# A change to a kernel

A Trainium2 kernel in raw Bass. Each change is traced through the code before it is run; then its result is given, and at the end why.

## The inputs

The reference program's inputs, by name, type and shape:

~~~text
x: float32 [3125, 48]
src: int32 [100000]
dst: int32 [100000]
edge_attr_16: float32 [100000, 16]
edge_type_8: int32 [100000]
edge_weight1: float32 [100000, 1]
L1_gnn_weight1: float32 [8, 48, 48]
L1_gnn_weight2: float32 [8, 48, 48]
L1_gnn_bias1: float32 [48]
L1_gnn_bias2: float32 [48]
L2_gnn_lap_coefs: float32 [11]
L2_gnn_mf_weights: float32 [1, 11, 1]
L3_gnn_W1: float32 [112, 128]
L3_gnn_b1: float32 [128]
L3_gnn_W2: float32 [128, 128]
L3_gnn_b2: float32 [128]
L3_gnn_W3: float32 [128, 48]
L3_gnn_b3: float32 [48]
~~~

## The kernel

This version passes the check below. Parts that the changes do not touch are left out, as marked.

~~~python
from contextlib import ExitStack
import math
import concourse.bass as bass
from concourse import mybir
ALU = mybir.AluOpType
ACT = mybir.ActivationFunctionType
AX = mybir.AxisListType
F32 = mybir.dt.float32
BF16 = mybir.dt.bfloat16
F16 = mybir.dt.float16
I32 = mybir.dt.int32
U32 = mybir.dt.uint32
P = 128
N, D = 3125, 48
E = 100000
NT = -(-N // P)
NP = NT * P
NREM = N - (NT - 1) * P
RE = 1024
RP = -(-E // RE)
RREM = E - (RP - 1) * RE
RB = (RP - 1) // 16 * 16
HE = 256
NH = RP * RE // HE
NC = 2 * NH
UNR = 28
STEP = 4
RING = 8
NS = NH // 2
NG = NH // 2
WINS = (10, 18)
WIN = max(WINS)
QS = WIN + 2
LASTBASE = NP - WIN
SC = 280
NPART = 4
SH = SC // NPART
QB = N // NT
RG = 4
NBK = NT * (8 // RG)
ST = SC + NBK + 6
SG = ST // 4
UG = (NC - SC) // 4
BODY = UG // 6
HALVES = (3, 3, 2, 3, 3, 2)
EARLIER = (0, 3, 6, 8, 11, 14)
PADC = ST - SC
NCX = NC + PADC
PAIRB = -(-NBK // 2)
WU, WT = 48, 144
BIGRANK = 49152.0
SROWS = [(0, 112), (112, 224), (224, ST)]
HOOKED = 5
HB = 4
ROUND = 8388608.0
ADJ = NT * NP
HP = P // 2
BLANK = 2 * NT
NW = BLANK + 1
REL = 8
HID = 128
# ... lines 62 to 67 stand in the diff
def jacobi():
    a = b = 1.0
    an, cn = [(a + b + 2.0) / 2.0], [0.0]
    for n in range(2, K + 1):
        nab = 2 * n + a + b
        an.append(nab * (nab - 1) * (nab - 2) / (2 * n * (nab - n) * (nab - 2)))
        cn.append(-(2 * (n + a - 1) * (n + b - 1) * nab) / (2 * n * (nab - n) * (nab - 2)))
    norm = []
    for i in range(K + 1):
        t1 = math.pow(2.0, a + b + 1) / (2 * i + a + b + 1)
        t2 = math.exp(math.lgamma(i + a + 1) - math.lgamma(i + a + b + 1))
        t3 = math.exp(math.lgamma(i + b + 1) - math.lgamma(i + 1))
        norm.append(math.sqrt(t1 * t2 * t3))
    return an, cn, norm
class Count:
    def __init__(self, eng, sem):
        self.eng, self.sem, self.n, self.base = eng, sem, 0, 0
    def did(self, instruction):
        self.n += 1
        instruction.then_inc(self.sem, 1)
    def all(self):
        self.eng.wait_ge(self.sem, self.base + self.n)
    def do(self, instruction):
        self.did(instruction)
        self.all()
def gnn(nc, x_d, src_d, dst_d, ea_d, et_d, ew_d, w1_d, w2_d, b1_d, b2_d, lap_d, mf_d,
        m1_d, mb1_d, m2_d, mb2_d, m3_d, mb3_d, out_d):
    ctx = ExitStack()
    with ctx:
        def sb(name, shape, dt):
            return ctx.enter_context(nc.sbuf_tensor(name, shape, dt))
        def sem(name):
            return ctx.enter_context(nc.semaphore(name))
        msg_table = nc.dram_tensor("msg_table", (NP * REL, D), F32, kind="Internal").ap()
        node_table = nc.dram_tensor("node_table", (NP, D), F32, kind="Internal").ap()
        rec_table = nc.dram_tensor("rec_table", (ST * P, 2), F32, kind="Internal").ap()
        src_rows = nc.dram_tensor("src_rows", (ST, P), BF16, kind="Internal").ap()
        rel_save = nc.dram_tensor("rel_save", (P, NC), F32, kind="Internal").ap()
        idx_save = nc.dram_tensor("idx_save", (P, NC), U32, kind="Internal").ap()
        rel_rows = nc.dram_tensor("rel_rows", (NC, P), BF16, kind="Internal").ap()
        adj = sb("adj", [P, ADJ], F16)
        scr = sb("scr", [P, 6744], F32)
        x = sb("x", [P, NT * D], F32)
        rel_b = sb("rel_b", [P, NCX], F32)
        norm_c = sb("norm_c", [P, NCX], F32)
        idx_msg = sb("idx_msg", [P, NCX], U32)
        idx_src = sb("idx_src", [P, NC], U32)
        iota_all = sb("iota_all", [P, NT * sum(WINS)], F16)
        iota_win = [iota_all[:, NT * WINS[1]:], iota_all[:, 0:NT * WINS[1]]]
        iota_256 = sb("iota_256", [P, 256], F16)
        iota_p = sb("iota_p", [P, 1], F32)
        ident = sb("ident", [P, P], F32)
        identh = sb("identh", [P, P], F16)
        identh2 = sb("identh2", [P, P], F16)
        onesh = sb("onesh", [P, 2], F16)
# ... lines 123 to 128 left out
        dinv_in = sb("dinv_in", [P, NT], F32)
        cnt_in = sb("cnt_in", [P, NT], F32)
        rec = sb("rec", [P, 3 * K + 1], F32)
        small = sb("small", [P, 64], F32)
        smi = sb("smi", [P, 16], I32)
        psum = ctx.enter_context(nc.psum_tensor("psum", [P, 8, 512], F32))
        psum_h = psum[:, :, :].bitcast(F16)
# ... lines 136 to 147 left out
        r_h = scr[:, 3 * NC:3 * NC + NH].bitcast(F16)
        iota_rep = scr[:, 3 * NC + NH:3 * NC + NH + P].bitcast(F16)
        QH = scr[:, 3 * NC + NH + P:3 * NC + NH + P + SC // 2].bitcast(F16)
# ... lines 151 to 229 left out
        s_xp = sem("s_xp")
        s_prop = sem("s_prop")
        s_bank = sem("s_bank")
# ... lines 233 to 255 left out
        CMP = side[0:NBK, 0:ST // 2].bitcast(F16)
# ... lines 257 to 274 left out
        PD = place(NW * 3 * HID // 2).bitcast(BF16)
# ... lines 276 to 282 left out
        MS = place(2 * 6 * D).bitcast(BF16).rearrange("p (s t j f) -> p s t j f", s=2, t=4, j=3)
# ... lines 284 to 311 left out
        s_gath = [sem(f"s_gath{k}") for k in range(4)]
        s_woh = sem("s_woh")
        s_seg = sem("s_seg")
        s_acc = sem("s_acc")
        s_shift = sem("s_shift")
        s_coef = sem("s_coef")
        s_lap = sem("s_lap")
        s_lapin = sem("s_lapin")
        s_coefb = sem("s_coefb")
        v_l2 = sem("v_l2")
        s_w3in = sem("s_w3in")
        s_node = sem("s_node")
        s_ht3 = sem("s_ht3")
        s_htc3 = sem("s_htc3")
        s_pd = sem("s_pd")
        s_pdc = sem("s_pdc")
        s_clamp = sem("s_clamp")
        s_relt = sem("s_relt")
        s_reltc = sem("s_reltc")
        s_relst = sem("s_relst")
        s_idx3 = sem("s_idx3")
        s_in3 = [sem(f"s_in3{k}") for k in range(4)]
        s_ef = [sem(f"s_ef{k}") for k in range(4)]
        s_rel3 = [sem(f"s_rel3{k}") for k in range(4)]
        s_t3 = sem("s_t3")
        s_gt = sem("s_gt")
        s_oht = sem("s_oht")
        s_z1 = sem("s_z1")
        s_r1 = sem("s_r1")
        s_z2 = sem("s_z2")
        s_r2 = sem("s_r2")
        s_w3 = sem("s_w3")
        s_msg = sem("s_msg")
        s_ohf = sem("s_ohf")
        s_seg3 = sem("s_seg3")
        s_acc3 = sem("s_acc3")
        s_shift3 = sem("s_shift3")
        v_mlp = sem("v_mlp")
        s_pdhi = sem("s_pdhi")
        s_pdr = sem("s_pdr")
        s_pdmid = sem("s_pdmid")
        s_mark = sem("s_mark")
        AN, CN, NORM = jacobi()
        block = ctx.enter_context(nc.Block())
        CH = [(q, m, min(8, NT - m)) for q in range(NT) for m in range(q, NT, 8)]
        LOWER = []
        for q, m, c in CH:
            LOWER.append((LOWER[-1] if LOWER else 0) + (m + c - 1 > q))
# ... lines 360 to 366 stand in the diff
        TR = scr[:, 6144:6144 + TPB * D].rearrange("p (q f) -> p q f", f=D)
        Z2, R2S = (scr[:, 1800 + k * 3 * TPB * D:1800 + (k + 1) * 3 * TPB * D].rearrange("p (q f) -> p q f", f=D) for k in range(2))
        BANKS = [(b * TPB, min(NT, (b + 1) * TPB)) for b in range(NB)]
        o = 4 * NC
        OHQ = scr[:, o:o + RING * NT * WIN // 2].bitcast(F16).rearrange("p (s c) -> p s c", s=RING)
        o += RING * NT * WIN // 2
        OHR = scr[:, o:o + 2 * HB * P // 2].bitcast(F16).rearrange("p (s r h c) -> p s r h c", s=2, r=P, h=2)
        o += 2 * HB * P // 2
        iota_r = iota_rep.rearrange("p (r c) -> p r c", r=P).unsqueeze(2).broadcast_to((P, P, 2, HB // 2))
        DCOL = scr[:, o:o + SC]
        RANK = scr[:, o + SC:o + 3 * SC].rearrange("p (s c) -> p s c", s=2)
        TRI = scr[:, o + 3 * SC:o + 3 * SC + P // 2].bitcast(F16)
        SPLIT = ST // 2
        FREC = ((0, SPLIT, rel_b[:, 0:ST].rearrange("p (c t) -> p c t", t=2)),
                (SPLIT, SC, norm_c[:, 0:2 * (SC - SPLIT)].rearrange("p (c t) -> p c t", t=2)))
        GAP = scr[0:1, 4 * NC:4 * NC + NH]
        NULL = x[:, 0:2 * ST]
        BR = x[:, 0:2 * SC].bitcast(F16).rearrange("p (s e c) -> p s e c", s=2, e=2)
        STEPW = x[0:SH, 672:672 + (2 * NPART - 1) * SH // 2].bitcast(F16)
        TOT = x[0:SH, 918:918 + NPART * NBK // 2].bitcast(F16)
        FLOOR = RANK[0:NBK, 0, :]
        OFF = x[0:NBK, 840:840 + SC]
        LO = x[0:NBK, 560:560 + SC // 2].bitcast(F16)
        HI = x[0:NBK, 700:700 + SC // 2].bitcast(F16)
        MSGC, SRCC = idx_msg[:, PADC:ST].bitcast(I32), idx_src[:, 0:SC].bitcast(I32)
        COUNT, BEGIN, BEGINP = small[0:NBK, 60:61], small[0:NBK, 61:62], small[0:NBK, 62:63]
        COUNTH = stat[0:NBK, 0:1].bitcast(F16)[:, 0:1]
        def cut(start, n):
            return slice(start, start + n) if isinstance(start, int) else bass.ds(start, n)
        PEEL = 54
        BEFORE = [j * len(CH) // (PEEL - 4) for j in range(PEEL - 3)]
        ROWDONE = [max(n for n, c in enumerate(CH) if c[0] == m) for m in range(NT)]
        COUNTED = [[] for _ in range(PEEL)]
        for m in range(NT):
            j = next(j for j in range(3, PEEL, 2) if BEFORE[min(j - 1, PEEL - 4)] > ROWDONE[m] and len(COUNTED[j]) < 2)
            COUNTED[j].append(m)
        def st(k, n=1):
            return stat[:, k * NT:(k + n) * NT]
        def bc(a, n=D):
            return a.unsqueeze(2).broadcast_to((a.shape[0], a.shape[1], n))
        @block.sync
        def _(sp):
            sp.wait_ge(s_fill, 4)
            for dst, src in ((dst_i, dst_d), (src_i, src_d), (typ_i, et_d), (nrm_f, ew_d.rearrange("e o -> (e o)"))):
                sp.dma_start(dst[0:RB, :], src[0:RB * RE].rearrange("(p c) -> p c", c=RE)).then_inc(s_in, 16)
                sp.dma_start(dst[RB:RP - 1, :], src[RB * RE:(RP - 1) * RE].rearrange("(p c) -> p c", c=RE)).then_inc(s_in, 16)
                sp.dma_start(dst[RP - 1:RP, 0:RREM], src[(RP - 1) * RE:E].rearrange("(p c) -> p c", c=RREM)).then_inc(s_in, 16)
            sp.wait_ge(s_null, 2)
# ... lines 415 to 435 left out
            sp.dma_start(small[0:1, 0:K + 1], lap_d.rearrange("(o k) -> o k", o=1)).then_inc(s_lapin, 16)
            sp.dma_start(small[0:1, 16:16 + K + 1], mf_d.rearrange("o k e -> o (k e)")).then_inc(s_lapin, 16)
# ... lines 438 to 455 left out
            sp.wait_ge(s_prop, (2 + K) * NB)
# ... lines 457 to 502 left out
        def _(pool):
            L = Count(pool, p_seq)
# ... lines 505 to 526 left out
            L.did(nc.gpsimd.memset(TRI, 1.0))
            L.do(nc.gpsimd.memset(STEPW, 1.0))
            L.did(nc.gpsimd.affine_select(out=TRI, in_=TRI, compare_op=ALU.is_gt, fill=0.0, base=0, pattern=[[1, P]], channel_multiplier=-1))
            L.did(nc.gpsimd.affine_select(out=STEPW, in_=STEPW, compare_op=ALU.is_gt, fill=0.0, base=-(NPART - 1) * SH, pattern=[[1, (2 * NPART - 1) * SH]], channel_multiplier=-1))
            L.do(nc.gpsimd.iota(CMP, pattern=[[1, ST]], base=0, channel_multiplier=0, allow_small_or_imprecise_dtypes=True))
            L.do(nc.gpsimd.affine_select(out=TRI, in_=TRI, compare_op=ALU.not_equal, fill=BIGRANK, base=0, pattern=[[-1, P]], channel_multiplier=1))
# ... lines 533 to 539 left out
            for n in range(K):
                nc.gpsimd.memset(rec[:, n:n + 1], 2.0 * AN[n]).then_inc(s_const, 1)
                nc.gpsimd.memset(rec[:, K + n:K + n + 1], CN[n]).then_inc(s_const, 1)
            for n in range(K + 1):
                nc.gpsimd.memset(rec[0:1, 2 * K + n:2 * K + n + 1], 1.0 / NORM[n]).then_inc(s_const, 1)
# ... lines 545 to 592 left out
        def _(pe):
# ... lines 594 to 666 left out
                        between(i * UNR + k)
                    pe.wait_ge(s_oh, h + k + 2)
                    for j in range(2):
                        last = nc.tensor.matmul(psum[:, 4 + k % 4, 0:NT * WINS[k % 2]], lhsT=OHR[:, k // (HB // 2) % 2, :, k % 2, j],
                                                rhs=OHQ[:, (2 * k + j) % RING, 0:NT * WINS[k % 2]], start=(j == 0), stop=False)
                    last.then_inc(s_used, 1)
                    if k == 0:
                        pe.load(pe_base[0], base_row[0:1, cut(i * UNR, STEP)])
                    b = pe.snap(pe_base[k // STEP % 2][k % STEP], min_val=0, max_val=LASTBASE)
                    pe.wait_ge(s_land, g + (k + 1))
                    nc.tensor.matmul(psum[:, 4 + k % 4, 0:NT * WINS[k % 2]], lhsT=identh2[:, :],
                                     rhs=adj3[:, :, bass.ds(b, WINS[k % 2])], start=False, stop=True).then_inc(s_built, 1)
                    if k % STEP == 1 and k + STEP < UNR:
                        pe.load(pe_base[(k // STEP + 1) % 2], base_row[0:1, cut(i * UNR + (k - 1 + STEP), STEP)])
            for i in range(HOOKED):
                steps(i, i * UNR, True)
            first = pe.alloc_register("pe_first")
            pe.reg_mov(first, HOOKED)
            with pe.Fori(0, most // WIN + 1) as p:
                with pe.Fori(pe.snap(first, min_val=0, max_val=HOOKED), NH // UNR) as i:
                    steps(i, pe.snap(p * NH + i * UNR), False)
                pe.reg_mov(first, 0)
            def transpose_pairs(turn, n, q, m0, c):
                ring = len(PAIRS[turn])
                if n >= ring:
                    pe.wait_ge(s_tx, turn * len(CH) + n - ring + 1)
                    pe.wait_ge(s_ty, turn * LOWER[-1] + LOWER[n - ring])
                bank = PAIRS[turn][n % ring]
                for j in range(c):
                    last = nc.tensor.transpose(psum_h[:, bank, j * P:(j + 1) * P], adj_blk[:, q, m0 + j, :], identh[:, :])
                for j in range(c):
                    if m0 + j > q:
                        last = nc.tensor.transpose(psum_h[:, bank + 1, j * P:(j + 1) * P], adj_blk[:, m0 + j, q, :], identh[:, :])
                last.then_inc(s_tp, 1)
            def degrees(m0, m1):
                for m in range(m0, m1):
                    for q in range(NT):
                        last = nc.tensor.matmul(psum[:, 0, m:m + 1], lhsT=adj_blk[:, q, m, :], rhs=onesh[:, 0:1], start=(q == 0), stop=(q == NT - 1))
                if m1 == NT:
                    last.then_inc(s_deg, 1)
            def propagate(parts, before):
                for b, (m0, m1) in enumerate(BANKS):
                    if b > 5:
                        pe.wait_ge(s_bank, before + (b - 4))
                    elif 0 < b < 4 and not (isinstance(before, int) and before == 0):
                        pe.wait_ge(s_bank, before + (b - 3))
                    if b == 0:
                        for c, (q0, q1) in enumerate(BANKS):
# ... lines 715 to 726 stand in the diff
            for n, chunk in enumerate(CH):
                transpose_pairs(0, n, *chunk)
            pe.wait_ge(s_tx, len(CH))
            pe.wait_ge(s_ty, LOWER[-1])
            degrees(0, NT)
            pe.wait_ge(s_degread, 1)
            for n in range(2):
                propagate(XP[n], n * NB)
            pe.wait_ge(s_bank, 2 * NB)
            def features(c, src, ready, bank):
                m0, m1 = HCH[c]
                for j in range(m1 - m0):
                    last = nc.tensor.transpose(psum[0:D, bank, j * P:(j + 1) * P], src[:, m0 + j, :], ident[:, :])
                last.then_inc(ready, 1)
            pe.wait_ge(s_w, 16 * 6)
            pe.wait_ge(s_h, 1)
            features(0, H, s_ht, 1)
            for c, (m0, m1) in enumerate(HCH):
                w = (m1 - m0) * P
                pe.wait_ge(s_htc, c + 1)
                for r in range(4):
                    nc.tensor.matmul(psum[:, 2 + r, 0:w], lhsT=W1R[:, r, :], rhs=HT[:, c % 2, 0:w], start=True, stop=True).then_inc(s_h1, 1)
                if c + 1 < len(HCH):
                    features(c + 1, H, s_ht, 1)
                pe.wait_ge(s_h1r, 4 * c + 4)
                for j in range(m1 - m0):
                    q = m0 + j
                    if q >= 2:
                        pe.wait_ge(s_h2c, q - 1)
                    for r in range(4):
                        last = nc.tensor.matmul(psum[:, 6 + q % 2, r * 96:(r + 1) * 96], lhsT=H1T[:, r, j * P:(j + 1) * P], rhs=W2R[:, r, :], start=True, stop=True)
                    last.then_inc(s_h2, 1)
            pe.wait_ge(s_back, 48)
            pe.wait_ge(s_h1r, 4 * len(HCH))
            pe.wait_ge(s_mw, 1)
            pe.wait_ge(s_cmp, 1)
            for f in range(2):
                for k, (j0, j1) in enumerate(SROWS):
                    nc.tensor.transpose(psum[:, 2 + f, j0:j1], BACK[k][0:j1 - j0, f:256:2], ident[0:j1 - j0, 0:j1 - j0])
            for k, (j0, j1) in enumerate(SROWS):
                m = j1 - j0
                nc.tensor.matmul(psum[:, 4, j0:j1], lhsT=MW[0:m, 2 * k:2 * k + 1].broadcast_to((m, P)), rhs=ident[0:m, 0:m], start=True, stop=True)
                nc.tensor.matmul(psum[0:1, 5, j0:j1], lhsT=MW[0:m, 2 * k + 1:2 * k + 2], rhs=ident[0:m, 0:m], start=True, stop=True)
            for k in range(2):
                nc.tensor.matmul(psum[:, 1, k * RP:(k + 1) * RP], lhsT=small[0:RP, 44 + k:45 + k].broadcast_to((RP, P)), rhs=ident[0:RP, 0:RP], start=True, stop=True)
            nc.tensor.matmul(psum[0:1, 0, 0:ST], lhsT=onesh[0:NBK, 0:1], rhs=CMP, start=True, stop=True).then_inc(s_scol, 1)
            pe.wait_ge(s_h2c, NT)
            pe.sem_inc(s_seg, 3)
            pe.wait_ge(s_most1, 1)
            pe.sem_inc(s_gg, 4)
            def in_degrees(m):
                pe.wait_ge(s_tx, len(CH) + ROWDONE[m] + 1)
                pe.wait_ge(s_ty, LOWER[-1] + LOWER[ROWDONE[m]])
                for q in range(NT):
                    last = nc.tensor.matmul(psum[:, USEG[0], P + m:P + m + 1], lhsT=adj_blk[:, q, m, :], rhs=onesh[:, 0:1], start=(q == 0), stop=(q == NT - 1))
# ... lines 782 to 836 left out
            nc.tensor.matmul(psum[:, 1, 0:K + 1], lhsT=ident[0:1, 0:1].broadcast_to((1, P)), rhs=small[0:1, 32:32 + K + 1], start=True, stop=True).then_inc(s_coefb, 1)
# ... lines 838 to 853 left out
            with pe.Fori(0, K // 2) as i:
                for u in range(2):
                    propagate(XP[u], pe.snap(i * (2 * NB) + (2 + u) * NB))
# ... lines 857 to 910 left out
            def sums(k, n):
# ... lines 912 to 914 left out
                for t in range(4):
                    last = nc.tensor.matmul(psum[:, 6 + k % 2, 0:PART], lhsT=OHF[:, k % 2, t, :],
# ... lines 917 to 946 left out
        def _(act):
# ... lines 948 to 1002 left out
            def lower_blocks(turn, n, q, m0, c):
                lo = max(m0, q + 1)
                if m0 + c > lo:
                    act.wait_ge(s_tp, turn * len(CH) + n + 1)
                    nc.scalar.activation(adj_blk[:, q, lo:m0 + c, :],
                                         psum_h[:, PAIRS[turn][n % len(PAIRS[turn])] + 1, (lo - m0) * P:c * P].rearrange("p (j r) -> p j r", r=P),
                                         ACT.Copy).then_inc(s_ty, 1)
            def root(n):
                act.wait_ge(s_var, n + 1)
                nc.scalar.activation(st(4), st(3), ACT.Sqrt).then_inc(s_root, 1)
# ... lines 1013 to 1061 left out
            nc.scalar.activation(small[0:1, 0:K + 1], small[0:1, 0:K + 1], ACT.Tanh).then_inc(s_lap, 1)
# ... lines 1063 to 1136 left out
        def _(dve):
# ... lines 1138 to 1153 left out
            V.did(vec.tensor_reduce(small[0:RP, 4:8], v4(dst_f), AX.X, ALU.max))
            V.do(vec.tensor_reduce(small[0:RP, 24:28], v4(t_a), AX.X, ALU.min))
            V.do(vec.tensor_scalar(small[0:RP, 0:4], small[0:RP, 24:28], float(N - 1), None, ALU.min))
            V.did(vec.tensor_reduce(small[0:RP, 8:10], small[0:RP, 0:4].rearrange("p (a b) -> p a b", b=2), AX.X, ALU.min))
            V.do(vec.tensor_reduce(small[0:RP, 10:12], small[0:RP, 4:8].rearrange("p (a b) -> p a b", b=2), AX.X, ALU.max))
# ... lines 1159 to 1161 left out
            V.did(vec.tensor_tensor(small[0:RP, 16:18], small[0:RP, 14:16], small[0:RP, 12:14], ALU.subtract))
            V.do(vec.tensor_tensor(small[0:RP, 18:22], small[0:RP, 4:8], small[0:RP, 0:4], ALU.subtract))
            V.did(vec.tensor_scalar(small[0:RP, 44:46], small[0:RP, 12:14], -float(HP), None, ALU.mult))
            V.did(vec.tensor_tensor(small[0:RP, 30:32], small[0:RP, 10:12], small[0:RP, 8:10], ALU.subtract))
            V.did(vec.tensor_reduce(small[0:RP, 22:23], small[0:RP, 18:22], AX.X, ALU.max))
            V.all()
            V.did(vec.tensor_tensor(small[0:RP, 44:46], small[0:RP, 44:46], small[0:RP, 8:10], ALU.add))
            V.did(vec.tensor_reduce(small[0:RP, 43:44], small[0:RP, 30:32], AX.X, ALU.max))
            V.do(vec.tensor_reduce(small[0:RP, 23:24], small[0:RP, 16:18], AX.X, ALU.max))
            vec.tensor_scalar(small[0:RP, 28:30], small[0:RP, 12:14], float(HP), None, ALU.mult).then_inc(s_statready, 1)
            dve.wait_ge(s_statready, 1)
            vec.tensor_tensor(v4(t_b), v4(dst_f), bc(small[0:RP, 0:4], HE), ALU.subtract).then_inc(s_rowready, 1)
# ... lines 1174 to 1181 left out
            vec.tensor_tensor(v2(t_c), v2(dst_f), bc(small[0:RP, 28:30], 2 * HE), ALU.subtract).then_inc(s_rowready, 1)
# ... lines 1183 to 1190 left out
            V.did(vec.tensor_reduce(small[0:1, 32:34], psum[0:1, 4, 0:2 * RP].rearrange("p (a b) -> p a b", b=RP), AX.X, ALU.max))
            V.did(vec.tensor_reduce(small[0:1, 38:39], psum[0:1, 4, 0:RP // 2], AX.X, ALU.max))
            V.did(vec.tensor_reduce(small[0:1, 46:47], psum[0:1, 7, 0:RP], AX.X, ALU.max))
# ... lines 1194 to 1201 left out
            V.did(vec.tensor_tensor(GAP[:, 0:NS], pair[:, :, 0], pair[:, :, 1], ALU.subtract))
            V.do(vec.tensor_tensor(GAP[:, NS:2 * NS - 1], pair[:, 1:NS, 0], pair[:, 0:NS - 1, 1], ALU.subtract))
            V.do(vec.tensor_tensor(GAP[:, 0:2 * NS - 1], GAP[:, 0:2 * NS - 1], GAP[:, 0:2 * NS - 1], ALU.mult))
            V.do(vec.tensor_reduce(small[0:1, 37:38], GAP[:, 0:2 * NS - 1], AX.X, ALU.min))
# ... lines 1206 to 1214 left out
            def window_codes(done):
# ... lines 1216 to 1219 left out
                for h in range(2):
                    vec.tensor_scalar(rel_a[:, h * NH:(h + 1) * NH], rel_a[:, h * NH:(h + 1) * NH], float(WINS[h]), None, ALU.subtract).then_inc(s_code, 1)
# ... lines 1222 to 1225 left out
            def bucket_codes():
# ... lines 1227 to 1231 left out
                V.do(vec.tensor_scalar(piece, piece, 1.5 * ROUND, None, ALU.subtract))
# ... lines 1233 to 1241 left out
            def tile_counts():
# ... lines 1243 to 1245 left out
                vec.tensor_scalar(COUNTH, COUNT, ROUND, None, ALU.subtract).then_inc(s_np, 1)
            def tile_starts():
# ... lines 1248 to 1253 left out
                V.do(vec.tensor_scalar(FLOOR, FLOOR, ROUND, float(P), ALU.subtract, ALU.mult))
                vec.tensor_copy(HI, FLOOR).then_inc(s_hilo, 1)
                vec.tensor_tensor(LO, OFF, FLOOR, ALU.subtract).then_inc(s_hilo, 1)
# ... lines 1257 to 1265 left out
            def places():
                dve.wait_ge(s_max, PAIRB)
                V.do(vec.tensor_tensor(RANK[:, 0, :], RANK[:, 0, :], RANK[:, 1, :], ALU.max))
                vec.tensor_scalar(idx_msg[:, PADC:ST], RANK[:, 0, :], BIGRANK, None, ALU.subtract).then_inc(s_slots, 1)
# ... lines 1270 to 1306 left out
                                                 r_h.rearrange("p (h c) -> p h c", h=2)[:, :, cut(i * UNR + k, HB // 2)].unsqueeze(1).broadcast_to((P, P, 2, HB // 2)),
                                                 ALU.is_equal)
                    last.then_inc(s_oh, 1)
            dve.wait_ge(s_iotar, 1)
            dve.wait_ge(s_code, 1)
            window_codes(3)
            dve.wait_ge(s_code, 6)
            dve.sem_inc(s_mark, 1)
            for i in range(HOOKED):
                steps(i, i * UNR, True)
            first = dve.alloc_register("dve_first")
            dve.reg_mov(first, HOOKED)
            with dve.Fori(0, most // WIN + 1) as p:
                c0 = dve.snap(p * 7)
                with dve.Fori(dve.snap(first, min_val=0, max_val=HOOKED), NH // UNR) as i:
                    steps(i, dve.snap(p * NH + i * UNR), False)
                dve.wait_ge(s_oh, p * NH + (NH + 1))
                dve.sem_inc(s_mark, 1)
                window_codes(c0 + 8)
                dve.wait_ge(s_land, p * NH + (NH + 2))
                for h in range(2):
                    vec.tensor_scalar(pair[:, :, h], pair[:, :, h], float(WINS[h]), float(LASTBASE), ALU.add, ALU.min).then_inc(s_code, 1)
                dve.wait_ge(s_code, c0 + 13)
                dve.sem_inc(s_mark, 1)
                dve.reg_mov(first, 0)
            dve.sem_inc(s_adj, 1)
            def upper_blocks(turn, n, q, m0, c):
                dve.wait_ge(s_tp, turn * len(CH) + n + 1)
                vec.tensor_copy(adj_blk[:, m0:m0 + c, q, :],
                                psum_h[:, PAIRS[turn][n % len(PAIRS[turn])], 0:c * P].rearrange("p (j r) -> p j r", r=P)).then_inc(s_tx, 1)
            roots = [0]
            def inv_root(out):
                dve.sem_inc(s_var, 1)
                roots[0] += 1
                dve.wait_ge(s_root, roots[0])
                V.do(vec.reciprocal(st(5), st(4)))
                V.do(vec.tensor_tensor(st(6), st(5), st(5), ALU.mult))
                V.do(vec.tensor_tensor(st(6), st(6), st(3), ALU.mult))
                V.do(vec.tensor_scalar(st(6), st(6), -0.5, 1.5, ALU.mult, ALU.add))
                V.do(vec.tensor_tensor(out, st(5), st(6), ALU.mult))
            def layernorm(h, t):
                V.do(vec.tensor_reduce(st(0), x3, AX.X, ALU.add))
                V.do(vec.tensor_scalar(st(1), st(0), 1.0 / D, None, ALU.mult))
                V.do(vec.tensor_tensor(h, x3, bc(st(1)), ALU.subtract))
                V.do(vec.tensor_tensor(t, h, h, ALU.mult))
                V.do(vec.tensor_reduce(st(2), t, AX.X, ALU.add))
                V.do(vec.tensor_scalar(st(3), st(2), 1.0 / D, 1e-5, ALU.mult, ALU.add))
                inv_root(st(7))
# ... lines 1355 to 1368 stand in the diff
            V.all()
            layernorm(PA, PB)
            dve.wait_ge(s_deg, 1)
            vec.tensor_scalar(st(3), psum[:, 0, 0:NT], 2.0, 1.0, ALU.mult, ALU.add).then_inc(s_degread, 1)
            dve.wait_ge(s_degread, 1)
            inv_root(st(8))
            V.do(vec.tensor_tensor(PA, PA, bc(st(8)), ALU.mult))
            for b in range(0, NB, 3):
                m0, m1 = BANKS[b][0], BANKS[b + 2][1]
                split(XP[0], PA[:, m0:m1, :], PB[:, m0:m1, :], m0, m1)
                dve.sem_inc(s_xp, 3)
            for n in range(2):
                for b, (m0, m1) in enumerate(BANKS):
# ... lines 1382 to 1388 stand in the diff
                    if n == 0:
                        V.do(vec.tensor_tensor(z, y, bc(st(8)[:, m0:m1]), ALU.mult))
                        split(XP[1], z, r, m0, m1)
                        dve.sem_inc(s_xp, 1)
                    else:
                        V.do(vec.tensor_tensor(x3[:, m0:m1, :], x3[:, m0:m1, :], y, ALU.add))
            V.all()
            V.did(vec.memset(W1R, 0.0))
            V.did(vec.memset(B1R, 0.0))
            V.do(vec.memset(W2R, 0.0))
            dve.sem_inc(s_wz, 1)
            layernorm(H, LNT)
            dve.sem_inc(s_h, 1)
            def features_out(c, dest, ready, done):
                dve.wait_ge(ready, c + 1)
                w = (HCH[c][1] - HCH[c][0]) * P
                vec.tensor_copy(dest[0:D, c % 2, 0:w], psum[0:D, 1, 0:w]).then_inc(done, 1)
            def sorted_rows():
                dve.wait_ge(s_back, 48)
                for k, (j0, j1) in enumerate(SROWS):
                    m = j1 - j0
                    v, vi = BACK[k][0:m, 0:256:2], MINT[0:m, :].bitcast(I32)
                    V.do(vec.tensor_scalar(MINT[0:m, :], v, 0.0, ROUND, ALU.is_lt, ALU.mult))
                    V.do(vec.tensor_tensor(MINT[0:m, :], MINT[0:m, :], v, ALU.add))
                    V.did(vec.tensor_reduce(MM[0:m, 2 * k:2 * k + 1], MINT[0:m, :], AX.X, ALU.min))
                    V.do(vec.tensor_reduce(MM[0:m, 2 * k + 1:2 * k + 2], v, AX.X, ALU.max))
                    V.do(vec.tensor_copy(vi, v))
                    V.do(vec.tensor_scalar(vi, vi, P - 1, None, ALU.bitwise_and))
                    V.do(vec.tensor_copy(SROW[0:m, k, :], vi))
                dve.sem_inc(s_srow, 1)
                for k, (j0, j1) in enumerate(SROWS):
                    m = slice(0, j1 - j0)
                    V.do(vec.tensor_scalar(MM[m, 2 * k:2 * k + 2], MM[m, 2 * k:2 * k + 2], float((N - 1) * P * REL), None, ALU.min))
                    V.do(vec.tensor_copy(MMI[m, 2 * k:2 * k + 2], MM[m, 2 * k:2 * k + 2]))
                    V.do(vec.tensor_scalar(MMI[m, 2 * k:2 * k + 2], MMI[m, 2 * k:2 * k + 2], 10, None, ALU.arith_shift_right))
                    V.do(vec.tensor_copy(MW[m, 2 * k:2 * k + 2], MMI[m, 2 * k:2 * k + 2]))
                    V.do(vec.tensor_tensor(MW[m, 2 * k + 1:2 * k + 2], MW[m, 2 * k + 1:2 * k + 2], MW[m, 2 * k:2 * k + 1], ALU.subtract))
                dve.sem_inc(s_mw, 1)
            features_out(0, HT, s_ht, s_htc)
            for c, (m0, m1) in enumerate(HCH):
                if c + 1 < len(HCH):
                    features_out(c + 1, HT, s_ht, s_htc)
                for q in range(m0, m1):
                    dve.wait_ge(s_h2, q + 1)
                    if q >= 2:
                        dve.wait_ge(s_tab[q % 2], 16 * (q // 2))
                    vec.tensor_copy(H2[:, q % 2, :], psum[:, 6 + q % 2, 0:384]).then_inc(s_h2c, 1)
                if c == 4:
# ... lines 1437 to 1443 left out
            V.do(vec.tensor_reduce(small[0:1, 38:39], psum[0:1, 5, 0:ST], AX.X, ALU.max))
            V.did(vec.tensor_scalar(QROW, psum[0:1, 0, 0:ST], 1.0, None, ALU.subtract))
# ... lines 1446 to 1459 left out
            low = psum[:, 1, 0:2 * RP].rearrange("p (k c) -> p c k", k=2)[:, (NG - UG) // 2:RP, :]
            V.do(vec.tensor_tensor(in_group, in_group, low.unsqueeze(3).broadcast_to((P, UG // 2, 2, 4)), ALU.subtract))
# ... lines 1462 to 1474 left out
            def tile_masks(s, c, n):
                vec.tensor_tensor(MG[:, s, :, :], bc(TYP[:, cut(c, 4)], RG), iota_256[:, 0:RG].unsqueeze(1).broadcast_to((P, 4, RG)), ALU.is_equal).then_inc(v_mask, 1)
                dve.wait_ge(v_mask, n + 1)
                vec.tensor_tensor(MG[:, s, :, :], MG[:, s, :, :], bc(norm_c[:, cut(c, 4)], RG), ALU.mult).then_inc(s_gmask, 1)
# ... lines 1479 to 1483 left out
            def tile_messages(k, c, e, begun):
                if begun:
                    dve.wait_ge(s_gseg, e - HALVES[(k - 1) % 6])
                for i in range(HALVES[k]):
                    dve.wait_ge(s_gtmp, e + (i + 3))
                    vec.tensor_reduce(WG[3 * (k % 2) + i], TMP1[3 * (k % 2) + i].rearrange("p (r f) -> p f r", f=D), AX.X, ALU.add)
# ... lines 1490 to 1554 left out
            dve.wait_ge(s_const, NCONST + 3 * K + 1)
            sm = lambda a, b: small[0:1, a:b]
            for n in range(1, K):
                V.do(vec.tensor_tensor(sm(n, n + 1), sm(n, n + 1), sm(n - 1, n), ALU.mult))
            V.do(vec.tensor_tensor(sm(32, 33 + K), sm(16, 17 + K), rec[0:1, 2 * K:3 * K + 1], ALU.mult))
            V.do(vec.tensor_tensor(sm(33, 33 + K), sm(33, 33 + K), sm(0, K), ALU.mult))
            dve.sem_inc(s_coef, 1)
            dve.wait_ge(s_coefb, 1)
            V.do(vec.tensor_copy(small[:, 48:48 + K + 1], psum[:, 1, 0:K + 1]))
            most = dve.value_load(passes[0:1, 1:2], min_val=0, max_val=BLANK)
            most1 = dve.value_load(passes[0:1, 3:4], min_val=0, max_val=4 * N)
            with dve.Fori(PEEL // 6, BODY) as i:
                body1(i, i)
            finish1(BODY - 1)
            with dve.If(most1 > WT - 1):
                with dve.Fori(0, most1 // WT) as p:
                    dve.wait_ge(s_acc, p * UG + (UG + 2))
                    dve.wait_ge(s_gacc, p * ST + (ST + 2))
                    for part, bases, w in ((rel_b[:, 0:ST], TILE1[:, 0:ST], WT), (rel_b[:, ST:NCX], TILE1[:, ST + 1:ST + 1 + UG], WU)):
                        vec.tensor_scalar(part, part, float(w), None, ALU.subtract).then_inc(s_shift, 1)
                        vec.tensor_scalar(bases, bases, float(w), float(N), ALU.add, ALU.min).then_inc(s_shift, 1)
                    dve.wait_ge(s_shift, p * 4 + 4)
                    dve.sem_inc(s_mark, 1)
                    body1(0, dve.snap(p * BODY + BODY), first=True)
                    with dve.Fori(1, BODY) as i:
                        body1(i, dve.snap(p * BODY + i + BODY))
                    finish1(dve.snap(p * BODY + (2 * BODY - 1)))
            dve.wait_ge(s_acc, dve.snap(most1 // WT * UG + (UG + 2)))
            dve.wait_ge(s_gacc, dve.snap(most1 // WT * ST + (ST + 2)))
            dve.sem_inc(s_l1done, 1)
            dve.wait_ge(s_deg, 2)
            V.do(vec.tensor_scalar(cnt_in[:, :], psum[:, USEG[0], P:P + NT], 2.0, None, ALU.mult))
            V.do(vec.tensor_scalar(st(3), cnt_in[:, :], 1.0, None, ALU.max))
            inv_root(st(7))
            V.do(vec.tensor_scalar(st(6), cnt_in[:, :], 0.0, None, ALU.is_gt))
            V.do(vec.tensor_tensor(dinv_in[:, :], st(7), st(6), ALU.mult))
            def join(acc, t):
                a = acc[:, 0:2 * NT * D].rearrange("p (q w f) -> p q w f", w=2, f=D)
                V.did(vec.memset(t[0:HP, 0:1, :], 0.0))
                V.did(vec.tensor_copy(t[HP:P, :, :], a[0:HP, :, 1, :]))
                V.do(vec.tensor_copy(t[0:HP, 1:NT, :], a[HP:P, 0:NT - 1, 1, :]))
                V.do(vec.tensor_tensor(t, t, a[:, :, 0, :], ALU.add))
            V.all()
            for c, (m0, m1) in enumerate(JOIN):
                dve.wait_ge(s_joint, c + 1)
                V.did(vec.tensor_tensor(x3[:, m0:m1, :], x3[:, m0:m1, :], psum[:, 5 + c, 0:(m1 - m0) * D].rearrange("p (q f) -> p q f", f=D), ALU.add))
            V.all()
            layernorm(PA, PB)
            for b in range(0, NB, 3):
                m0, m1 = BANKS[b][0], BANKS[b + 2][1]
# ... lines 1605 to 1616 stand in the diff
                    new = (PB, PA)[u]
                    n = i * 2 + u
                    L.do(vec.tensor_scalar(st(0), dinv_in[:, :], rec[:, bass.ds(n, 1)], None, ALU.mult))
                    for b, (m0, m1) in enumerate(BANKS):
# ... lines 1621 to 1638 stand in the diff
            dve.sem_inc(s_oht, 4)
            V.did(vec.memset(HT3[0:D, NP:], 0.0))
            V.did(vec.memset(ACC3, 0.0))
            V.did(vec.memset(TILE3[0:1, 0:2], BLANK))
            V.did(vec.tensor_copy(TILE3[0:1, 2:2 + NG], tile_row[:, :]))
            V.all()
            dve.sem_inc(s_shift3, 2)
            for c, (m0, m1) in enumerate(HCH):
                dve.wait_ge(s_ht3, c + 1)
                vec.tensor_copy(HT3[0:D, m0 * P:m1 * P], psum[0:D, 1 + 2 * (c % 2), 0:(m1 - m0) * P]).then_inc(s_htc3, 1)
            pos, inv = st(2), st(1)
            V.did(vec.tensor_scalar(st(0), cnt_in[:, :], 1.0, None, ALU.max))
            V.do(vec.tensor_scalar(pos, cnt_in[:, :], 0.0, None, ALU.is_gt))
            V.did(vec.reciprocal(inv, st(0)))
            dve.wait_ge(s_w3in, 16 * 8)
            for c in range(len(WCH) + 1):
                if c == 3:
                    V.did(vec.tensor_tensor(LNT3, B3R.unsqueeze(1).broadcast_to((P, NT, D)), bc(pos), ALU.mult))
                if c == 6:
                    V.did(vec.tensor_tensor(x3, x3, H3, ALU.add))
                if c == 9:
                    V.all()
                    V.did(vec.tensor_tensor(x3, x3, LNT3, ALU.add))
                if c < len(WCH):
                    w0, w1 = WCH[c]
                    if c >= 2:
                        dve.wait_ge(s_pdc, c - 1)
                    dve.wait_ge(s_pdhi, c + 1)
                    vec.tensor_tensor(PDR[:, c % 2, 0:(w1 - w0) * HID].rearrange("p (q f) -> p q f", f=HID),
                                      psum[:, 2 + c % 4, 0:(w1 - w0) * HID].rearrange("p (q f) -> p q f", f=HID),
                                      PD[:, w0 * 3 * HID:w1 * 3 * HID].rearrange("p (q j f) -> p q j f", j=3, f=HID)[:, :, 0, :], ALU.subtract).then_inc(s_pdr, 1)
                if c:
                    w0, w1 = WCH[c - 1]
                    X = PD[:, w0 * 3 * HID:w1 * 3 * HID].rearrange("p (q j f) -> p q j f", j=3, f=HID)
                    dve.wait_ge(s_pdr, c)
                    dve.wait_ge(s_pdmid, c)
                    vec.tensor_tensor(X[:, :, 2, :], PDR[:, (c - 1) % 2, 0:(w1 - w0) * HID].rearrange("p (q f) -> p q f", f=HID), X[:, :, 1, :], ALU.subtract).then_inc(s_pdc, 1)
            dve.sem_inc(s_acc3, 2)
            def one_hot_t(k, n, used):
                dve.wait_ge(s_rel3[k], used)
                dve.wait_ge(s_z1, n + 1)
                vec.tensor_scalar(OHT[:, k % 2, :], REL_ROW[:, k, :], iota_p[:, 0:1], None, ALU.is_equal).then_inc(s_oht, 1)
            def one_hot(k, n, cols):
                dve.wait_ge(s_seg3, n + 1)
                for t in range(4):
                    last = vec.tensor_scalar(OHF[:, k % 2, t, :], iota_256[:, 0:P], REL3[:, cols(t)], None, ALU.is_equal)
                last.then_inc(s_ohf, 1)
            def message(k, n, m):
                dve.wait_ge(s_w3, n + 3)
                z, X = psum[:, 5, 0:4 * D].rearrange("p (t f) -> p t f", t=4), MS[:, k % 2, :, :, :]
                vec.tensor_copy(X[:, :, 0, :], z).then_inc(v_mlp, 1)
                dve.wait_ge(v_mlp, m + 1)
                vec.tensor_tensor(MSR, z, X[:, :, 0, :], ALU.subtract).then_inc(v_mlp, 1)
                dve.wait_ge(v_mlp, m + 2)
                vec.tensor_copy(X[:, :, 1, :], MSR).then_inc(v_mlp, 1)
                dve.wait_ge(v_mlp, m + 3)
                vec.tensor_tensor(X[:, :, 2, :], MSR, X[:, :, 1, :], ALU.subtract).then_inc(s_msg, 1)
            def add_sums(k, n, window, m):
                dve.wait_ge(s_seg3, n + 3)
                dve.wait_ge(s_acc3, n + 2)
                vec.tensor_reduce(SUM3, psum[:, 6 + k % 2, 0:PART].rearrange("p (j f) -> p f j", j=3), AX.X, ALU.add).then_inc(v_mlp, 1)
# ... lines 1700 to 1716 left out
            with dve.Fori(0, most // 2 + 1) as p:
# ... lines 1718 to 1731 left out
                vec.tensor_scalar(REL3, REL3, float(P), None, ALU.subtract).then_inc(s_shift3, 1)
# ... lines 1733 to 1737 left out
            for m0, m1 in OUT:
                V.do(vec.tensor_tensor(JOIN3[:, m0:m1, :], JOIN3[:, m0:m1, :], bc(inv[:, m0:m1]), ALU.mult))
# ... lines 1740 to 1759 left out
~~~

## The check

Each version is built for the chip and then run in the instruction-level simulator with its race detector on. The run must end, and the outputs must be finite and agree with the reference within bounds. A version can fail by a data race, a semaphore race, a deadlock, NaN or inf, wrong values, a read of memory that it has not written, or a refusal by the build. The simulator fills memory that was never written with NaN and refuses most reads of bytes that still belong to an earlier tile.

## Change 1, to the kernel above

~~~diff
--- before.py
+++ after.py
@@ -62,6 +62,8 @@
 EF = 16
 K = 10
 PART = 3 * D
+XPART = 2 * D
+LOW = 4096.0
 TPB = 3
 NB = -(-NT // TPB)
 BIG = 16384.0
@@ -360,7 +362,7 @@
         adj_blk = adj[:, :].rearrange("p (q m r) -> p q m r", m=NT, r=P)
         PAIRS = ((0, 2, 4, 6), (0,))
         NCONST = 8
-        XP = [scr[:, k * 1800:(k + 1) * 1800].bitcast(BF16).rearrange("p (q j f) -> p q j f", j=3, f=D) for k in range(2)]
+        XP = [scr[:, k * 1800:k * 1800 + NT * D].bitcast(F16).rearrange("p (q j f) -> p q j f", j=2, f=D) for k in range(2)]
         PA = scr[:, 3600:4800].rearrange("p (q f) -> p q f", f=D)
         PB = scr[:, 4800:6000].rearrange("p (q f) -> p q f", f=D)
         TY = scr[:, 6000:6000 + TPB * D].rearrange("p (q f) -> p q f", f=D)
@@ -715,12 +717,12 @@
                             pe.wait_ge(s_xp, before + (c + 1))
                             for q in range(q0, q1):
                                 for m in range(TPB):
-                                    last = nc.tensor.matmul(psum[:, m, 0:PART], lhsT=adj_blk[:, q, m, :], rhs=parts[:, q, :, :],
+                                    last = nc.tensor.matmul(psum[:, m, 0:XPART], lhsT=adj_blk[:, q, m, :], rhs=parts[:, q, :, :],
                                                             start=(q == 0), stop=(q == NT - 1))
                     else:
                         for m in range(m0, m1):
                             for q in range(NT):
-                                last = nc.tensor.matmul(psum[:, 3 + (b - 1) % 5, (m - m0) * PART:(m - m0 + 1) * PART], lhsT=adj_blk[:, q, m, :],
+                                last = nc.tensor.matmul(psum[:, 3 + (b - 1) % 5, (m - m0) * XPART:(m - m0 + 1) * XPART], lhsT=adj_blk[:, q, m, :],
                                                         rhs=parts[:, q, :, :], start=(q == 0), stop=(q == NT - 1))
                     last.then_inc(s_prop, 1)
             pe.wait_ge(s_adj, 1)
@@ -1355,14 +1357,17 @@
                 V.do(vec.scalar_tensor_tensor(h, h, 0.0, bc(st(7)), ALU.max, ALU.mult))
             def bank_of(b):
                 if b == 0:
-                    return psum[:, 0:TPB, 0:PART].rearrange("p m (c f) -> p m f c", c=3)
-                return psum[:, 3 + (b - 1) % 5, 0:(BANKS[b][1] - BANKS[b][0]) * PART].rearrange("p (m c f) -> p m f c", c=3, f=D)
+                    return psum[:, 0:TPB, 0:D], psum[:, 0:TPB, D:XPART]
+                both = psum[:, 3 + (b - 1) % 5, 0:(BANKS[b][1] - BANKS[b][0]) * XPART].rearrange("p (m c f) -> p m c f", c=2, f=D)
+                return both[:, :, 0, :], both[:, :, 1, :]
+            def sum_of(y, b):
+                high, low = bank_of(b)
+                return vec.scalar_tensor_tensor(y, low, 1.0 / LOW, high, ALU.mult, ALU.add)
             def split(parts, z, r, m0, m1):
                 X = parts[:, m0:m1, :, :]
                 V.do(vec.tensor_copy(X[:, :, 0, :], z))
                 V.do(vec.tensor_tensor(r, z, X[:, :, 0, :], ALU.subtract))
-                V.do(vec.tensor_copy(X[:, :, 1, :], r))
-                V.do(vec.tensor_tensor(X[:, :, 2, :], r, X[:, :, 1, :], ALU.subtract))
+                V.do(vec.tensor_scalar(X[:, :, 1, :], r, LOW, None, ALU.mult))
             for n, chunk in enumerate(CH):
                 upper_blocks(0, n, *chunk)
             dve.wait_ge(s_x, 32)
@@ -1382,7 +1387,7 @@
                     w = m1 - m0
                     z, y, r = PA[:, m0:m1, :], TY[:, 0:w, :], TR[:, 0:w, :]
                     dve.wait_ge(s_prop, n * NB + b + 1)
-                    vec.tensor_reduce(y, bank_of(b), AX.X, ALU.add).then_inc(s_bank, 1)
+                    sum_of(y, b).then_inc(s_bank, 1)
                     dve.wait_ge(s_bank, n * NB + b + 1)
                     V.do(vec.scalar_tensor_tensor(y, y, 2.0, z, ALU.mult, ALU.add))
                     V.do(vec.tensor_tensor(y, y, bc(st(8)[:, m0:m1]), ALU.mult))
@@ -1605,12 +1610,13 @@
                 V.do(vec.tensor_tensor(Z2[:, 0:m1 - m0, :], PA[:, m0:m1, :], bc(dinv_in[:, m0:m1]), ALU.mult))
                 split(XP[0], Z2[:, 0:m1 - m0, :], R2S[:, 0:m1 - m0, :], m0, m1)
                 dve.sem_inc(s_xp, 3)
+            V.did(vec.tensor_scalar(st(8), dinv_in[:, :], LOW, None, ALU.mult))
             V.do(vec.memset(PB, 0.0))
             V.do(vec.scalar_tensor_tensor(x3, PA, small[:, 48:49], x3, ALU.mult, ALU.add))
             dve.wait_ge(s_relback, 16)
             vec.tensor_scalar(CLAMP, REL3, -1.0, float(P), ALU.max, ALU.min).then_inc(s_clamp, 1)
             L = Count(dve, v_l2)
-            PER = 2 * (1 + 8 * NB)
+            PER = 2 * (1 + 6 * NB)
             with dve.Fori(0, K // 2) as i:
                 L.base = dve.snap(i * PER)
                 for u in range(2):
@@ -1621,18 +1627,16 @@
                         w = m1 - m0
                         y, r, pn = TY[:, 0:w, :], TR[:, 0:w, :], new[:, m0:m1, :]
                         dve.wait_ge(s_prop, i * (2 * NB) + ((2 + u) * NB + b + 1))
-                        vec.tensor_reduce(y, bank_of(b), AX.X, ALU.add).then_inc(s_bank, 1)
+                        sum_of(y, b).then_inc(s_bank, 1)
                         dve.wait_ge(s_bank, i * (2 * NB) + ((2 + u) * NB + b + 1))
                         L.do(vec.tensor_tensor(y, y, bc(st(0)[:, m0:m1]), ALU.mult))
                         L.do(vec.scalar_tensor_tensor(pn, pn, rec[:, bass.ds(n + K, 1)], y, ALU.mult, ALU.add))
+                        X = XP[1 - u][:, m0:m1, :, :]
+                        L.did(vec.tensor_tensor(X[:, :, 0, :], pn, bc(dinv_in[:, m0:m1]), ALU.mult))
+                        L.do(vec.tensor_tensor(r, pn, bc(st(8)[:, m0:m1]), ALU.mult))
+                        L.do(vec.scalar_tensor_tensor(X[:, :, 1, :], X[:, :, 0, :], -LOW, r, ALU.mult, ALU.add))
+                        dve.sem_inc(s_xp, 1)
                         L.did(vec.scalar_tensor_tensor(x3[:, m0:m1, :], pn, small[:, bass.ds(n + 49, 1)], x3[:, m0:m1, :], ALU.mult, ALU.add))
-                        L.do(vec.tensor_tensor(y, pn, bc(dinv_in[:, m0:m1]), ALU.mult))
-                        X = XP[1 - u][:, m0:m1, :, :]
-                        L.do(vec.tensor_copy(X[:, :, 0, :], y))
-                        L.do(vec.tensor_tensor(r, y, X[:, :, 0, :], ALU.subtract))
-                        L.do(vec.tensor_copy(X[:, :, 1, :], r))
-                        L.do(vec.tensor_tensor(X[:, :, 2, :], r, X[:, :, 1, :], ALU.subtract))
-                        dve.sem_inc(s_xp, 1)
                 assert L.n == PER
             layernorm(H3, LNT3)
             dve.sem_inc(s_h, 1)
~~~

### Trace

1. The diff, hunk by hunk.
 - a. It adds `XPART = 2 * D` = 96 and `LOW = 4096.0`.
 - b. `XP` becomes two F16 parts instead of three BF16 parts, in `scr[:, k*1800 : k*1800+1200]`.
 - c. `propagate` writes 96 columns per tile: banks 0..2 for b = 0, and bank `3 + (b-1) % 5` otherwise.
 - d. `bank_of` returns a high and a low view. `sum_of` replaces the reduce. `split` writes two parts, the second scaled by LOW.
 - e. In the two-pass loop `sum_of` carries the `s_bank` increment.
 - f. `st(8)` is rewritten as `dinv_in * LOW`, and `PER` becomes `2*(1+6*NB)`.
 - g. The Jacobi loop body is reordered: the parts of `X` come first, then `s_xp`, then the `x3` update.

2. Sizes. NT = 25, D = 48, TPB = 3, NB = 9. One XP holds 25*2*48 = 2400 F16 elements, which is 1200 fp32 words, so the rearrange fits. XP[0] is words 0..1199 and XP[1] is 1800..2999. `Z2` and `R2S` occupy 1800..2663 inside XP[1]'s range, and PA starts at 3600. The slices only shrink inside their old ranges, so no new neighbour is touched.

3. PSUM layout. For b = 0 the output is `psum[:, m, 0:XPART]`, 96 columns in banks 0, 1 and 2. For other b the columns are (m-m0)*96 to at most 288 of 512, one bank. Readers: b = 0 reads columns 0:48 and 48:96; the others view `0:w*96` as (m, c=2, f=48). For the last bank w = 1, giving 96 columns. Writer and reader agree. `adj_blk` is F16 and `parts` is now F16, so the matmul no longer mixes two 16-bit types.

4. Do the numbers hold? The high part is z rounded to F16, so the residual is at most about 2^-11 of |z|; times 4096 it is about 2|z|, well within F16 range for normalised features. The sum is high + low/4096. As arithmetic this closes.

5. Operands of `sum_of`: `vec.scalar_tensor_tensor(y, low, 1.0 / LOW, high, ALU.mult, ALU.add)`. `low` and `high` both come from `bank_of`, and both branches return slices of `psum`. The instruction therefore has two tensor inputs in PSUM; the scalar is an immediate. Is that allowed? The Trainium skill's PSUM page says a VectorE instruction may take at most one tensor input from PSUM, and that with two the chip reads the second as zeros and reports no error. The exceptions named there, pointer scalars and the two MATCH_VALUE_LOAD pairs, do not apply. The old `tensor_reduce(y, bank_of(b), ...)` had one PSUM input. Other printed two-input instructions, such as `vec.tensor_tensor(MSR, z, X[:, :, 0, :], ...)`, pair PSUM with SBUF. So this is a new operand form outside the rules, issued on each of the nine banks of both two-pass trips and all ten Jacobi steps. If nothing refused it, `high` would read as zero and y would be low/4096, the main part lost.

6. `split` in the unrolled passes. `V.do(tensor_copy)` writes the high part, `V.do(subtract)` writes r, and `V.do(tensor_scalar ... LOW)` writes the low part. Each waits, and `s_xp` is raised after the last. Order is kept.

7. `st(8)`. Its earlier use, the degree root, is read in the two-pass loop. The new `V.did(... st(8) ...)` comes after those reads and is followed by `V.do(vec.memset(PB, 0.0))`, whose wait covers both. `layernorm` touches st(0) to st(7) only. The write precedes the loop's first read under a wait.

8. The count in the Jacobi loop. Per bank: y scaled (1), pn (2), X high by `did` (3), r (4), X low (5), x3 by `did` (6). With st(0) that is 1 + 54 per u and 110 per trip, equal to `PER = 2*(1+54)`. The assertion holds. The `X` high write is covered by the `L.do` on r before the low part reads it, and `s_xp` follows the wait on the low part.

9. The moved `x3` update. The old order put `L.did(... x3 ...)` before further `L.do` calls, so each bank ended waited. Now it is the last instruction of the bank. For b = 0..7 the next bank's `L.do` covers it. At b = 8, u = 0, the `L.do` on st(0) for u = 1 covers it. At the end of trip i, the next trip's first `L.do` waits for base (i+1)*110 + 1, which covers it too.

10. What covers it in the last trip, i = 4, u = 1, b = 8? Count 550 is never awaited there. The next lines are `assert L.n == PER`, which emits nothing, and `layernorm(H3, LNT3)`, whose first instruction is `V.do(vec.tensor_reduce(st(0), x3, AX.X, ALU.add))`. It reads `x3[:, 24:25, :]`, the bytes the last update writes. `V.do` waits after its own instruction, on another semaphore. The skill's VectorE page says the drain does not make a same-engine read-after-write safe. This is a second fault, an unordered write and read of x.

11. Bank reuse. `s_bank` is still raised by the only reader of a bank, and `propagate`'s waits at b > 5 and 0 < b < 4 are untouched. `s_xp` still rises 3 per three banks or 1 per bank. No deadlock follows.

12. Weighing. Two faults stand. The two-PSUM operand is present in every `sum_of` on every schedule and exists in the instruction itself, so it is met when the kernel is built, if the builder enforces the rule. The missing wait before `layernorm(H3, LNT3)` shows only when the simulation reaches the end of the Jacobi loop; it would be the first failure if the build lets the operand pass. The forecast is a refusal by the build for the operand, with a data race on `x3` as the close alternative.

Verdict before the run: the build refuses it (chance of passing: 6 in 100).

### Result

The version was refused by the build.

~~~text
AssertionError: scalar_tensor_tensor: in0 and in1 cannot both be in PSUM; an instruction reads at most one non-scalar input from PSUM (copy one to SBUF first)
  line 1761, in kernel: gnn(nc, *args)
  line 1138, in gnn: @block.vector
  line 1390, in _: sum_of(y, b).then_inc(s_bank, 1)
  line 1365, in sum_of: return vec.scalar_tensor_tensor(y, low, 1.0 / LOW, high, ALU.mult, ALU.add)
~~~

## Trying a fix

Step 5 found this fault: the refused `in0` and `in1` at line 1365 are `low` and `high`, both views of `psum`, first reached from line 1390. Step 10's missing wait on the last `x3` update is mended in the same patch.

~~~diff
--- before.py
+++ after.py
@@ -1361,7 +1361,8 @@
                 both = psum[:, 3 + (b - 1) % 5, 0:(BANKS[b][1] - BANKS[b][0]) * XPART].rearrange("p (m c f) -> p m c f", c=2, f=D)
                 return both[:, :, 0, :], both[:, :, 1, :]
-            def sum_of(y, b):
+            def sum_of(count, y, b):
                 high, low = bank_of(b)
-                return vec.scalar_tensor_tensor(y, low, 1.0 / LOW, high, ALU.mult, ALU.add)
+                count.do(vec.tensor_scalar(y, low, 1.0 / LOW, None, ALU.mult))
+                return vec.tensor_tensor(y, y, high, ALU.add)
             def split(parts, z, r, m0, m1):
                 X = parts[:, m0:m1, :, :]
@@ -1388,5 +1389,5 @@
                     z, y, r = PA[:, m0:m1, :], TY[:, 0:w, :], TR[:, 0:w, :]
                     dve.wait_ge(s_prop, n * NB + b + 1)
-                    sum_of(y, b).then_inc(s_bank, 1)
+                    sum_of(V, y, b).then_inc(s_bank, 1)
                     dve.wait_ge(s_bank, n * NB + b + 1)
                     V.do(vec.scalar_tensor_tensor(y, y, 2.0, z, ALU.mult, ALU.add))
@@ -1617,5 +1618,5 @@
             vec.tensor_scalar(CLAMP, REL3, -1.0, float(P), ALU.max, ALU.min).then_inc(s_clamp, 1)
             L = Count(dve, v_l2)
-            PER = 2 * (1 + 6 * NB)
+            PER = 2 * (1 + 7 * NB)
             with dve.Fori(0, K // 2) as i:
                 L.base = dve.snap(i * PER)
@@ -1628,5 +1629,5 @@
                         y, r, pn = TY[:, 0:w, :], TR[:, 0:w, :], new[:, m0:m1, :]
                         dve.wait_ge(s_prop, i * (2 * NB) + ((2 + u) * NB + b + 1))
-                        sum_of(y, b).then_inc(s_bank, 1)
+                        sum_of(L, y, b).then_inc(s_bank, 1)
                         dve.wait_ge(s_bank, i * (2 * NB) + ((2 + u) * NB + b + 1))
                         L.do(vec.tensor_tensor(y, y, bc(st(0)[:, m0:m1]), ALU.mult))
@@ -1639,4 +1640,5 @@
                         L.did(vec.scalar_tensor_tensor(x3[:, m0:m1, :], pn, small[:, bass.ds(n + 49, 1)], x3[:, m0:m1, :], ALU.mult, ALU.add))
                 assert L.n == PER
+            dve.wait_ge(v_l2, K // 2 * PER)
             layernorm(H3, LNT3)
             dve.sem_inc(s_h, 1)
~~~

Each instruction of `sum_of` now has one PSUM input, and `s_bank` rises only after both halves are read. The first goes through `V` or `L` and is waited on; seven counts per bank give PER = 2 * (1 + 63) = 128. After the loop the wait for 640 covers the last `x3` update. The risk left is F16 accuracy, or a race with work in left-out lines; the same three buffers keep their places, so a pass is likely. Chance of passing: 84 in 100.

The patched version passed the check.

The run confirms that the patched version builds and passes; it was not run on a chip. The patch cures the operand fault and keeps the change's two F16 parts. It gives up the single instruction of `sum_of`: each bank now takes two instructions with a wait between them. The wait for 640 was not run alone, so its need rests on step 10's reasoning. The printed lines show no other place to mend.

## Why change 1 failed

A VectorE instruction may take one tensor input from PSUM, and an immediate does not count. The limit comes from the Trainium skill's PSUM page, and the builder enforces it. Before the change `tensor_reduce(y, bank_of(b), AX.X, ALU.add)` summed the parts of one PSUM view, so a second tensor input never arose.

The trace in hindsight. The forecast was right, and step 5 decided it. The result settles the doubt left in step 12, whether the builder enforces the limit: it does. Step 9's cover at the end of a trip, the next trip's first `L.do`, holds for i = 0 to 3; there is no next trip after i = 4, and step 10 rightly treats that trip apart.

Step 10's second fault was never simulated, since the failing version was refused by the build. The patched version waits for it before `layernorm(H3, LNT3)`, so its pass agrees with the finding but does not prove it. The count of 110 in step 8 was right for the failing version.

To carry over. When a VectorE instruction is given a second tensor input, as where one replaces a reduce over one PSUM view, check in which memory each tensor input lies, since only one may be in PSUM. When an instruction that is counted but not waited on is moved to the end of a loop body, check what waits for it after the final trip.
